# A change to a kernel

A Trainium2 kernel in raw Bass for eight cores. Each change is traced through the code before it is run; then its result is given, and at the end why.

## The inputs

The reference program's inputs, by name, type and shape, before any split over the cores:

~~~text
L0_attn_x: float32 [16, 256, 128]
L0_attn_w_q: float32 [128, 1024]
L0_attn_w_k: float32 [128, 1024]
L0_attn_w_v: float32 [128, 2048]
L0_attn_w_a: float32 [128, 16]
L0_attn_w_b: float32 [128, 16]
L0_attn_w_g: float32 [128, 2048]
L0_attn_w_out: float32 [2048, 128]
L0_attn_A_log: float32 [16]
L0_attn_dt_bias: float32 [16]
L0_attn_conv_q: float32 [1024, 4]
L0_attn_conv_k: float32 [1024, 4]
L0_attn_conv_v: float32 [2048, 4]
L0_attn_norm_w: float32 [128]
L0_ffn_gate_w: float32 [8, 128]
L0_ffn_wg: float32 [8, 128, 176]
L0_ffn_wu: float32 [8, 128, 176]
L0_ffn_wd: float32 [8, 176, 128]
L0_ffn_swg: float32 [128, 352]
L0_ffn_swu: float32 [128, 352]
L0_ffn_swd: float32 [352, 128]
~~~

## The kernel

This version passes the check below. Parts that the changes do not touch are left out, as marked.

~~~python
from contextlib import ExitStack
import concourse.bass as bass
from concourse import mybir
F32 = mybir.dt.float32
I32 = mybir.dt.int32
BF16 = mybir.dt.bfloat16
ALU = mybir.AluOpType
ACT = mybir.ActivationFunctionType
AX_X = mybir.AxisListType.X
CORES = 8
P = 128
HEADS = 16
DK = 64
DV = 128
TAPS = 4
SEQS = 2
PARTS = 2
TILES = SEQS * PARTS
SEQ = PARTS * P
TOKS = SEQS * SEQ
HALF_TOKS = SEQS * P
UNITS = 4
UH = HEADS // UNITS
PAIRS = UH * TILES
SUB = 32
SUBS = P // SUB
HALF = P // 2
EXPERTS = 8
INTER = 176
# ... lines 30 to 38 stand in the diff
Q_SCALE = DK ** -0.5
NO_DECAY = -(2.0 ** 15)
C_ID, C_LE, C_GT, C_IND = 0, P, 2 * P, 3 * P
C_END = C_IND + SUB
ORDER = {
    "sync": """
        sub_out.0 sub_out.1 sub_in.0 sub_out.2 sub_out.3 sub_done.0 sub_in.1 blocks.0 blocks.1 sub_done.1
        blocks.2 blocks.3 experts_in store.0 store.1""",
    "tensor": """
        open>0 proj.0.0>1 ab>2 proj.0.1>3 proj.0.2>4 proj.0.3>5 proj.1.0>6 vproj.0.0>7 proj.1.1>0 vproj.0.1>2
        proj.1.2>1 vproj.0.2>3 proj.1.3>4 vproj.0.3>5 proj.2.0>6 proj.2.1>7 proj.2.2>0 norms.0>1 proj.2.3>2
        normsT.0>4 proj.3.0>1 decay.0.0>6 proj.3.1>4 decay.0.1>3 decay.0.2>6 decay.0.3>3 norms.1>7 decay.1.0>6
# ... lines 51 to 71 left out
    "scalar": """
# ... lines 73 to 82 left out
        vsilu.2.0 vsilu.2.1 W64.2.1 Y32.3 vt.2.0 vt.2.1 vt.2.2 TY.3 vt.2.3 turn.1.1 Y64.3.0 vproj.3.0 y.2.0
        vproj.3.1 Y64.3.1 vproj.3.2 state.2 vproj.3.3 vsilu.3.0 o.2.0 squares.2.0 vsilu.3.1 WY.3 y.2.1 vt.3.0
        W64.3.0 vt.3.1 o.2.1 y.3.0 squares.2.1 W64.3.1 vt.3.2 state.3 vt.3.3 o.3.0 gate.3.0 squares.3.0 gate.3.1
        turn.2.0 gate.3.2 turn.2.1 gate.3.3 y.3.1 o.3.1 turn.3.0 squares.3.1 hT.0 up.0.0.0 logits.0 up.0.0.1
        turn.3.1 up.0.0.2 up.0.1.0 up.0.1.1 up.0.1.2 up.0.2.0 up.0.2.1 up.0.2.2 up.0.3.0 hT.1 up.0.3.1 up.0.3.2
        logits.1 up.0.4.0 up.0.4.1 up.0.4.2 up.1.0.0 up.1.0.1 up.1.0.2 up.1.1.0 up.1.1.1 up.1.1.2 up.1.2.0
        up.1.2.1 up.1.2.2 up.1.3.0 up.1.3.1 up.1.3.2 up.1.4.0 up.1.4.1 up.1.4.2""",
    "vector": """
        open ab conv.0.0 conv.0.1 log_decays.0 conv.0.2 log_decays.1 conv.0.3 log_decays.2 conv.1.0 log_decays.3
# ... lines 92 to 143 stand in the diff
    for word in ORDER[engine].split():
        name, *at = word.split(">")[0].split(".")
        out.append((name, *map(int, at)))
    return out
def banks_of():
    return [[int(b) for b in word.split(">")[1]] for word in ORDER["tensor"].split()]
def fills_of(step):
    what, *at = step
    by_parity = {"kk": 1, "qk": 1, "y": 1, "o": 1, "turn": 1, "ks": 0, "qs": 0}
    if what == "open":
# ... lines 154 to 159 left out
def build_layer(nc, x, w_q, w_k, w_v, w_a, w_b, w_g, w_out, A_log, dt_bias, conv_q, conv_k, conv_v,
# ... lines 161 to 164 left out
    place, bank_of, before, held = {}, {}, {}, {}
# ... lines 166 to 173 left out
    with ExitStack() as ctx:
        def sb(name, shape, dt=F32):
            return ctx.enter_context(nc.sbuf_tensor(name, shape, dt))
        def sem(name):
            return ctx.enter_context(nc.semaphore(name))
# ... lines 179 to 201 left out
        xin = sb("xin", [P, TILES, P])
        xn = sb("xn", [P, TILES, P])
# ... lines 204 to 215 left out
        ktok = [t[:, :, :].rearrange("p m (h d) -> p m h d", h=2) for t in (xn, sb("ktok", [P, 4, P]))]
# ... lines 217 to 227 left out
        hT = xT
        wexp = sb("wexp", [P, TILES, EXPERTS])
        sub_in = nc.dram_tensor("sub_in", (UNITS, PAIRS, SUBS, SUB, SUB), F32, kind="Internal").ap()
        sub_out = nc.dram_tensor("sub_out", (2, UNITS, PAIRS, SUBS, SUB, SUB), F32, kind="Internal").ap()
        def rows(name, n=HEADS):
            return sb(name, [P, TILES, n])[:, :, :]
        early = state[:, 0].rearrange("p m d -> p (m d)")
        ab_arg, ab_exp = (early[:, i * TILES * 2 * HEADS:(i + 1) * TILES * 2 * HEADS].rearrange("p (c n) -> p c n", c=TILES) for i in range(2))
# ... lines 236 to 248 stand in the diff
        def bank(*key):
            return banks[bank_of[key]]
        filled = {k: sem(f"{k}_filled") for k in kinds}
        read = {k: sem(f"{k}_read") for k in kinds}
        def await_fill(eng, *key):
            eng.wait_ge(filled[key[0]], place[key])
        def await_read(eng, *key):
            eng.wait_ge(read[key[0]], place[key])
        x_in, ab_in, small_in, con_in, qk0_in, qk_in, v0_in, gate_in, o_in, route_in = (
            sem(n) for n in ("x_in", "ab_in", "small_in", "con_in", "qk0_in", "qk_in", "v0_in", "gate_in",
                             "o_in", "route_in"))
        up_in, down_in = sem("up_in"), sem("down_in")
        decay_row_ready, x_normed, ab_args, ab_exps, g_ready = (
            sem(n) for n in ("decay_row_ready", "x_normed", "ab_args", "ab_exps", "g_ready"))
        proj_tap, vproj_tap, gm_ready, bars_ready, conv_done, vconv_done = (
            sem(n) for n in ("proj_tap", "vproj_tap", "gm_ready", "bars_ready", "conv_done", "vconv_done"))
        k_silu, q_silu, k_squares, q_squares, v_silu = (
            sem(n) for n in ("k_silu", "q_silu", "k_squares", "q_squares", "v_silu"))
        m_ready, r_ready, sub_stored, sub_loaded, inv_solved, inv_stored = (
            sem(n) for n in ("m_ready", "r_ready", "sub_stored", "sub_loaded", "inv_solved", "inv_stored"))
        blocks_in, right_in = ([sem(f"{n}{i}") for i in range(2)] for n in ("blocks_in", "right_in"))
        t_zeroed, kscaled, gamma_negated, o_squared, gated, w_o_scaled, units_set, neg_b_ready, weighed = (
            sem(n) for n in ("t_zeroed", "kscaled", "gamma_negated", "o_squared", "gated", "w_o_scaled", "units_set", "neg_b_ready", "weighed"))
# ... lines 272 to 278 stand in the diff
            return v.unsqueeze(3).broadcast_to([P, v.shape[1], v.shape[2], n])
        def by_pair(v):
            return v.rearrange("p (s k) t -> p s k t", s=SEQS)
        def flat(v):
            return v.rearrange("p m t -> p (m t)")
        def by_seq(v):
            return v.rearrange("p (s t) -> p s t", s=SEQS)
        def of_part(t, part):
            return t[:, SEQS * part:SEQS * (part + 1)]
        def tok_cols(part, seq):
            return slice(SEQ * seq + P * part, SEQ * seq + P * (part + 1))
# ... lines 290 to 294 left out
        with nc.Block() as block:
            @block.sync
            def _(sp):
                sp.dma_start(xin[:, 0::SEQS, :], x[0].rearrange("(c p) d -> p c d", p=P)).then_inc(x_in, 16)
# ... lines 299 to 307 left out
                sp.dma_start(taps_v[:, :, :], conv_v.rearrange("(j p) w -> p j w", p=P)).then_inc(v0_in, 16)
# ... lines 309 to 313 left out
                def sub_out_step(u):
                    await_read(sp, "kk", u, 1, 1)
# ... lines 316 to 318 left out
                def sub_in_step(pair):
                    sp.wait_ge(sub_stored, 16 * SUBS * 2 * (pair + 1))
                    sp.dma_start(sub_n[pair], sub_in[2 * pair:2 * pair + 2].rearrange("u g b s t -> (u g b) s t")).then_inc(sub_loaded, 16)
                def sub_done_step(pair):
                    for m, t in ((0, sub_w[pair]), (1, sub_t[pair])):
                        sp.wait_ge(inv_solved, 2 * pair + m + 1)
                        sp.dma_start(sub_out[m, 2 * pair:2 * pair + 2].rearrange("u g b s t -> (u g b) s t"), t).then_inc(inv_stored, 16)
# ... lines 326 to 335 left out
                def experts_in():
# ... lines 337 to 339 left out
                    await_fill(sp, "vproj", UNITS - 1, 3)
                    sp.dma_start(w_up2[:, 0:EXPERTS * INTER].rearrange("p (e i) -> p e i", e=EXPERTS), wu.rearrange("e h i -> h e i")).then_inc(up_in, 16)
                    sp.dma_start(w_up2[:, EXPERTS * INTER:], swu).then_inc(up_in, 16)
                    await_fill(sp, "gate", UNITS - 1, TILES - 1)
# ... lines 344 to 350 left out
                def store(h):
                    await_read(sp, "down", h, EXPERTS // 2, 1)
                    sp.dma_start(out.rearrange("s (c p) d -> p c s d", p=P)[:, h], xin[:, SEQS * h:SEQS * (h + 1), :]).then_inc(stored, 16)
                mine = {"experts_in": experts_in, "store": store, "sub_out": sub_out_step, "sub_in": sub_in_step, "sub_done": sub_done_step, "blocks": blocks_step}
# ... lines 355 to 359 left out
            def _(pe):
# ... lines 361 to 363 left out
                def claim(*key):
                    if key in before:
                        await_read(pe, *before[key])
                def open_step():
                    pe.wait_ge(warm_up_set, 1)
                    zeros = flat(y64[:, 0:P // HALF, :])
                    for _ in range(WARM_UPS):
                        mm(bank("xT")[:, 0:P], zeros, zeros)
                    pe.wait_ge(con_in, 16)
                    for c in range(TILES):
                        pe.wait_ge(x_normed, c + 1)
                        last = T.transpose(bank("xT")[:, tok_cols(c // SEQS, c % SEQS)], xn[:, c, :], ident)
                    last.then_inc(filled["xT"], 1)
                def ab_():
                    claim("ab")
                    pe.wait_ge(ab_in, 32)
                    await_read(pe, "xT")
                    for c in range(TILES):
                        last = mm(bank("ab")[:, 2 * HEADS * c:2 * HEADS * (c + 1)], xT[:, tok_cols(c // SEQS, c % SEQS)], w_ab[:, :])
                    last.then_inc(filled["ab"], 1)
                def gam():
                    claim("gam")
                    pe.wait_ge(g_ready, 1)
                    mm(bank("gam")[:, 0:SEQS * HEADS], le_mask, g_tok[:, SEQS:, :]).then_inc(filled["gam"], 1)
                def proj(u, i):
                    claim("proj", u, i)
                    pe.wait_ge(*((qk0_in, 64) if u == 0 else (qk_in, 32)))
                    await_read(pe, "xT")
                    at = (HEADS * DK if i < 2 else 0) + UH * DK * u + P * (i % 2)
                    mm(bank("proj", u, i)[:, :], w_qk[:, at:at + P], xT[:, :]).then_inc(filled["proj"], 1)
                def decay(u, g):
# ... lines 395 to 399 left out
                    mm(bank("decay", u, g)[:, :], ident16, bars16[:, :].unsqueeze(1).broadcast_to([P, 4, P]),
                       start=False).then_inc(filled["decay"], 1)
                def norms(u):
# ... lines 403 to 406 left out
                    last.then_inc(filled["norms"], 1)
                def normsT(u):
                    claim("normsT", u)
                    await_read(pe, "norms", u)
                    for c in range(TILES):
                        last = T.transpose(bank("normsT", u)[:, P * c:P * (c + 1)], squares_of(u)[:, 0, tok_cols(c // SEQS, c % SEQS)], ident)
                    last.then_inc(filled["normsT"], 1)
# ... lines 414 to 423 left out
                def kk(u, part):
                    pe.wait_ge(k_silu, u + 1)
                    both_parities(("kk", u, part), u, part, lambda par, seq, k2, m: (head_T(u, k2, par, part, seq),) * 2)
                def qk(u, part):
# ... lines 428 to 435 left out
                def vt(u, g):
# ... lines 437 to 441 left out
                    last.then_inc(filled["vt"], 1)
                def gate(u, c):
                    claim("gate", u, c)
                    pe.wait_ge(gate_in, 16)
                    mm(bank("gate", u, c)[:, :], xT[:, tok_cols(c // SEQS, c % SEQS)],
                       w_gate[:, UH * DV * u:UH * DV * (u + 1)]).then_inc(filled["gate"], 1)
# ... lines 448 to 455 left out
                def TY(u):
                    claim("TY", u)
                    pe.wait_ge(blocks_in[u % 2], 16 * 5 * (u // 2 + 1))
                    await_read(pe, "Y32", u)
# ... lines 460 to 463 left out
                def WY(u):
                    claim("WY", u)
                    pe.wait_ge(blocks_in[u % 2], 16 * 5 * (u // 2 + 1))
                    await_read(pe, "Y32", u)
# ... lines 468 to 473 left out
                def Y64(u, h):
                    claim("Y64", u, h)
                    await_read(pe, "TY", u)
# ... lines 477 to 480 left out
                def W64(u, h):
                    claim("W64", u, h)
                    await_read(pe, "Y64", u, h)
                    await_read(pe, "WY", u)
# ... lines 485 to 487 left out
                def ktok_(u):
# ... lines 489 to 491 left out
                    last.then_inc(filled["ktok"], 1)
                def y(u, part):
                    await_read(pe, "W64", u, part)
# ... lines 495 to 533 left out
                def attn(u, part):
# ... lines 535 to 541 left out
                    last.then_inc(filled["attn"], 1)
                def hidden_T(h):
# ... lines 544 to 547 left out
                    for seq in range(SEQS):
                        pe.wait_ge(h_normed, SEQS * h + seq + 1)
                        last = T.transpose(bank("hT", h)[:, P * seq:P * (seq + 1)], xn[:, SEQS * h + seq, :], ident)
                    last.then_inc(filled["hT"], 1)
                def logits(h):
                    claim("logits", h)
                    pe.wait_ge(route_in, 16)
                    await_read(pe, "hT", h)
# ... lines 556 to 558 left out
                    last.then_inc(filled["logits"], 1)
                def up(h, i, j):
                    pe.wait_ge(up_in, 64)
                    await_read(pe, "hT", h)
# ... lines 563 to 577 left out
                    last.then_inc(filled["up"], 1)
                def down(h, i):
                    pe.wait_ge(down_in, 16 * 6)
                    pe.wait_ge(down_zeroed, 1)
                    await_read(pe, "up", h, i, 2)
# ... lines 583 to 586 left out
                    for seq in range(SEQS):
# ... lines 588 to 595 left out
                        for e in range(2):
                            r = slice(HALF * e, HALF * (e + 1))
                            last = mm(bank("down", h, i, e)[:, t], z[r, 2, t], w_down[r, n, 2, :], start=False)
                            if seq == SEQS - 1:
                                last.then_inc(filled["down"], 1)
                    if i == 0:
                        last.then_inc(filled["down"], 1)
                mine = {"open": open_step, "ab": ab_, "gam": gam, "proj": proj, "decay": decay, "norms": norms, "normsT": normsT, "kk": kk, "qk": qk, "vproj": vproj,
# ... lines 604 to 610 left out
            def _(act):
                A = nc.scalar
                act.dma_start(xin[:, 1::SEQS, :], x[1].rearrange("(c p) d -> p c d", p=P)).then_inc(x_in, 16)
# ... lines 614 to 619 left out
                def open_step():
                    await_fill(act, "xT")
                    A.activation(xT[:, :], bank("xT")[:, :], ACT.Copy).then_inc(read["xT"], 1)
# ... lines 623 to 625 left out
                def gam():
                    await_fill(act, "gam")
                    A.activation(gamma.rearrange("p s h -> p (s h)"), bank("gam")[:, 0:SEQS * HEADS], ACT.Exp).then_inc(read["gam"], 1)
# ... lines 629 to 635 left out
                def decay_exp(u, g):
                    await_fill(act, "decay", u, g)
                    A.activation(flat(eb[:, u, g]), bank("decay", u, g)[:, :], ACT.Exp).then_inc(read["decay"], 1)
                def copy_norms(u):
                    await_fill(act, "norms", u)
                    A.activation(squares_of(u)[:, 0, :], bank("norms", u)[:, :], ACT.Copy).then_inc(read["norms"], 1)
# ... lines 642 to 647 left out
                def newest_taps_v(u, i):
# ... lines 649 to 651 left out
                    A.activation(vT[:, i, :], bank("vproj", u, i)[:, :], ACT.Copy,
                                 scale=taps_v[:, UH * u + i, TAPS - 1:TAPS]).then_inc(vproj_tap, 1)
# ... lines 654 to 657 left out
                def copy_v(u, g):
                    await_fill(act, "vt", u, g)
                    A.activation(flat(vr[:, u % 2, g]), bank("vt", u, g)[:, :], ACT.Copy).then_inc(read["vt"], 1)
# ... lines 661 to 704 left out
                def squares(u, part):
                    for par in range(2):
                        g = 2 * part + par
                        if part:
                            await_read(act, "qs", u, par)
                        else:
                            await_read(act, "o", u, 0, par)
# ... lines 712 to 724 left out
                def route_exp(h):
                    await_read(act, "logits", h)
                    A.activation(of_part(rt[1], h), of_part(rt[0], h), ACT.Exp).then_inc(route_exps, 1)
                def silu_up(h, i, j):
                    m = place["up", h, i, j] - 1
                    rows_ = min(P, SHARED - P * j) if i == 0 else P
                    await_fill(act, "up", h, i, j)
                    if m >= 4:
                        act.wait_ge(read["up"], m - 3)
                    A.activation(silu_of[0:rows_, m % 4, :], bank("up", h, i, j)[0:rows_, 0:HALF_TOKS], ACT.Silu).then_inc(up_silu, 1)
                mine = {"open": open_step, "ab": ab_, "gam": gam, "proj": newest_taps_qk, "decay": decay_exp,
# ... lines 736 to 743 left out
            def _(dve):
                V = nc.vector
                steps = [0]
                def link(ins):
                    steps[0] += 1
                    ins.then_inc(dve_step, 1)
                    dve.wait_ge(dve_step, steps[0])
                chain = {}
                def chain_wait(name):
                    if name in chain:
                        dve.wait_ge(dve_step, chain[name])
                def chain_mark(name, ins):
# ... lines 756 to 774 stand in the diff
                    steps[0] += TILES
                    dve.wait_ge(dve_step, steps[0])
                    for c in range(TILES):
# ... lines 778 to 786 stand in the diff
                    return v.unsqueeze(1).broadcast_to([P, TILES, HEADS])
                def open_step():
                    for e in range(EXPERTS):
                        V.memset(rank_row[:, e:e + 1], float(EXPERTS - e))
                    dve.wait_ge(x_in, 16 * SEQS)
                    layernorm()
                def decay_args():
                    dve.wait_ge(decay_row_ready, 1)
                    link(V.tensor_scalar(decay_row[:, :], decay_row[:, :], -1.0, None, ALU.mult))
                    await_fill(dve, "ab")
                    ab = bank("ab")[:, 0:TILES * 2 * HEADS].rearrange("p (c n) -> p c n", c=TILES)
                    link(V.tensor_tensor(lin, ab[:, :, 0:HEADS], every_tile(dt_row[:, :]), ALU.add))
                    V.tensor_copy(ab_arg[:, :, HEADS:], ab[:, :, HEADS:]).then_inc(read["ab"], 1)
                    V.scalar_tensor_tensor(out=ab_arg[:, :, 0:HEADS], in0=lin, scalar=-1.0, in1=lin, op0=ALU.mult,
                                           op1=ALU.max).then_inc(ab_args, 1)
                def log_decays(k):
# ... lines 803 to 805 left out
                    chain_wait("log_decays")
                    def series(n):
                        return lambda: V.scalar_tensor_tensor(out=t3, in0=t3, scalar=1.0 / n, in1=t2, op0=ALU.add, op1=ALU.mult)
                    ins = [
# ... lines 810 to 822 left out
                    if k == 15:
                        ins.then_inc(g_ready, 1)
                    else:
                        chain_mark("log_decays", ins)
                def conv(what, u, i, dst, t, tap_done):
# ... lines 828 to 830 left out
                    for d in range(2, TAPS):
                        ins = V.scalar_tensor_tensor(out=dst[:, :, d:], in0=src[:, :, 0:SEQ - d], scalar=t[:, TAPS - 1 - d:TAPS - d],
# ... lines 833 to 835 left out
                    ins.then_inc(read[what], 1)
                def conv_qk(u, i):
                    conv("proj", u, i, qkT[:, u, i, :], (taps_k if i < 2 else taps_q)[:, 2 * u + i % 2, :], proj_tap)
                def conv_v(u, i):
                    conv("vproj", u, i, vT[:, i, :], taps_v[:, UH * u + i, :], vproj_tap)
                def of_unit(t, u):
                    return t[:, :, UH * u:UH * (u + 1)]
                def norms(u):
                    await_fill(dve, "normsT", u)
                    z = z_qk[:, u]
                    V.tensor_scalar(z.rearrange("p c (i h) -> p c i h", h=2),
# ... lines 847 to 853 stand in the diff
                    V.scalar_tensor_tensor(out=of_unit(neg_b, u), in0=rk, scalar=-1.0, in1=of_unit(beta_tok, u),
                                           op0=ALU.mult, op1=ALU.mult).then_inc(neg_b_ready, 1)
                def kk(u, part):
                    for par in range(2):
                        g = 2 * part + par
# ... lines 859 to 875 stand in the diff
                def solve(pair, j, k):
                    rows_, cols = j + 1, SUB - 1 - j
                    n, w = sub_n[pair], sub_w[pair]
                    prod = sub_t[pair].rearrange("p a b -> p (a b)")[:, 0:rows_ * cols].rearrange("p (a b) -> p a b", a=rows_)
                    if j == 0 and k == 0:
                        dve.wait_ge(units_set, 2 * pair + 2)
                        dve.wait_ge(sub_loaded, 16 * (pair + 1))
                    chain_wait(f"solve{pair}")
                    if k == 0:
                        chain_mark(f"solve{pair}", V.tensor_tensor(prod, w[:, 0:rows_, j].unsqueeze(2).broadcast_to([P, rows_, cols]),
                                                                   n[:, j, j + 1:].unsqueeze(1).broadcast_to([P, rows_, cols]), ALU.mult))
                        return
                    ins = V.tensor_tensor(w[:, 0:rows_, j + 1:], w[:, 0:rows_, j + 1:], prod, ALU.add)
                    if j < SUB - 2:
                        chain_mark(f"solve{pair}", ins)
                    else:
                        ins.then_inc(inv_solved, 1)
                def sub_done(pair):
                    dve.wait_ge(inv_solved, 2 * pair + 1)
                    V.tensor_copy(sub_t[pair], sub_w[pair].rearrange("p a b -> p b a")).then_inc(inv_solved, 1)
                def qk(u, part):
# ... lines 897 to 902 left out
                    for par in range(2):
                        e = flat(eb[:, u, 2 * part + par])
                        await_fill(dve, "qk", u, part, par)
                        V.scalar_tensor_tensor(out=e, in0=bank("qk", u, part, par)[:, :], scalar=-1.0, in1=e, op0=ALU.mult,
                                               op1=ALU.mult).then_inc(read["qk"], 1)
                def ktok_use(u):
                    dve.wait_ge(kscaled, 2 * u + 2)
                    await_fill(dve, "ktok", u)
                    V.tensor_tensor(ktok[u % 2].rearrange("p m h d -> p (m h) d"),
                                    bank("ktok", u)[:, :].rearrange("p (n d) -> p n d", d=DK),
                                    kscale[:, u].rearrange("p s h -> p (s h)").unsqueeze(2).broadcast_to([P, 2 * UH, DK]),
                                    ALU.mult).then_inc(read["ktok"], 1)
                def from_state(what, u, t):
                    for par in range(2):
# ... lines 917 to 921 left out
                        else:
                            await_read(dve, "o", u, 1, par)
# ... lines 924 to 929 left out
                def sums(u, part):
                    dve.wait_ge(o_squared, 2 * u + part + 1)
                    dve.wait_ge(q_floor, u + 1)
                    V.scalar_tensor_tensor(out=of_part(o_z[:, u], part), in0=of_part(o_ssq[:, u], part), scalar=1.0 / DV,
                                           in1=of_part(z_qk[:, u, :, UH:], part), op0=ALU.mult, op1=ALU.add).then_inc(o_z_ready, 1)
                def gating(u, part):
                    for par in range(2):
                        g = 2 * part + par
                        await_read(dve, "gate", u, SEQS * part + 1)
                        dve.wait_ge(o_fac_ready, 2 * u + part + 1)
                        for m, (seq, k2) in enumerate(pairs_of):
                            h = 2 * k2 + par
                            v = vr[:, u % 2, g, m, :]
                            last = V.scalar_tensor_tensor(out=v, in0=v, scalar=o_fac[:, u, SEQS * part + seq, h:h + 1],
                                                          in1=sgate[:, u % 2, g, m, :], op0=ALU.mult, op1=ALU.mult)
                        last.then_inc(gated, 1)
                def attn(u, part):
                    await_fill(dve, "attn", u, part)
                    if u:
                        await_read(dve, "attn", u - 1, part)
                    to = flat(of_part(xin, part))
# ... lines 951 to 958 stand in the diff
                            ins = V.bn_stats(stats[:, c, :], xin[:, c, :])
                    elif k == 1:
# ... lines 961 to 972 stand in the diff
                    return v.unsqueeze(2).broadcast_to([P, SEQS, EXPERTS])
                def logits(h, k):
                    top = of_part(rtmax, h)
                    scores = bank("logits", h)[:, 0:SEQS * EXPERTS].rearrange("p (c e) -> p c e", c=SEQS)
                    if k == 0:
                        await_fill(dve, "logits", h)
                        chain_mark("route", V.tensor_reduce(out=top, in_=scores, axis=AX_X, op=ALU.max))
                    else:
                        chain_wait("route")
                        V.tensor_tensor(of_part(rt[0], h), scores, over_experts(top), ALU.subtract).then_inc(read["logits"], 1)
                def route(h, k):
# ... lines 984 to 988 left out
                    chain_wait("route")
# ... lines 990 to 1004 left out
                def up(h, i, j):
                    m = place["up", h, i, j] - 1
                    rows_ = min(P, SHARED - P * j) if i == 0 else P
                    await_fill(dve, "up", h, i, j)
                    dve.wait_ge(up_silu, m + 1)
                    if i >= 2:
                        await_fill(dve, "down", h, i - 2, min(i - 2, 1))
                    V.tensor_tensor(z_of[0:rows_, h, i % 2, j, :], bank("up", h, i, j)[0:rows_, HALF_TOKS:], silu_of[0:rows_, m % 4, :],
                                    ALU.mult).then_inc(read["up"], 1)
                def down(h, i):
                    if i == 0:
                        await_fill(dve, "down", h, i, 0)
                        to = flat(of_part(xin, h))
                        V.tensor_tensor(to, bank("down", h, i, 0)[:, 0:HALF_TOKS], to, ALU.add).then_inc(read["down"], 1)
                        return
                    chain_wait("route")
                    for e in range(2):
                        await_fill(dve, "down", h, i, e)
                        dve.wait_ge(read["down"], place["down", h, i, e] - 1)
                        for seq in range(SEQS):
                            c = SEQS * h + seq
                            n = 2 * (i - 1) + e
# ... lines 1027 to 1033 stand in the diff
                        "gating": gating, "attn": attn, "hnorm": hidden_norm, "logits": logits, "route": route, "up": up, "down": down}
                for what, *at in steps_of("vector"):
                    if what in mine:
                        mine[what](*at)
            @block.gpsimd
            def _(pool):
                G = nc.gpsimd
                G.memset(y64[:, 0:P // HALF, :], 0.0).then_inc(warm_up_set, 1)
                pool.wait_ge(con_in, 16)
# ... lines 1043 to 1050 stand in the diff
                    G.memset(sub_w[pair], 0.0).then_inc(units_set, 1)
                    pool.wait_ge(units_set, 2 * pair + 1)
                    G.memset(sub_w[pair].rearrange("p a b -> p (a b)")[:, 0:area:SUB + 1], 1.0).then_inc(units_set, 1)
                def gam():
                    await_read(pool, "gam")
                    G.tensor_scalar(neg_gamma, gamma, -1.0, None, ALU.mult).then_inc(gamma_negated, 1)
                def experts_in():
                    await_fill(pool, "gate", UNITS - 1, TILES - 1)
                    pool.wait_ge(r_ready, 4 * UNITS)
                    for lo in (0, HALF):
                        last = G.memset(w_down[lo:lo + HALF - REST, 0:EXPERTS // 2, 2, :], 0.0)
                    last.then_inc(down_zeroed, 1)
                def gm_step(u, g):
# ... lines 1064 to 1066 left out
                    if n > 2:
                        pool.wait_ge(filled["decay"], n - 2)
# ... lines 1069 to 1071 left out
                def add_tap(dst, buffer, done):
                    dst, src = by_seq(dst), by_seq(buffer)
                    G.tensor_tensor(dst[:, :, 1:], dst[:, :, 1:], src[:, :, 0:SEQ - 1], ALU.add).then_inc(done, 1)
                def conv_add(u, i):
                    await_read(pool, "proj", u, i)
                    add_tap(qkT[:, u, i, :], squares_of(u)[:, i, :], conv_done)
                def vconv_add(u, i):
                    await_read(pool, "vproj", u, i)
                    add_tap(vT[:, i, :], flat(vr[:, u % 2, i]), vconv_done)
                def weigh(u, g):
                    pool.wait_ge(neg_b_ready, u + 1)
                    await_read(pool, "decay", u, g)
                    e = by_pair(eb[:, u, g])
                    G.tensor_tensor(e, e, over_cols(at_unit(neg_b, u, g // 2, g % 2), P), ALU.mult).then_inc(weighed, 1)
                def lengthen(u, g):
                    part, par = g // 2, g % 2
                    await_read(pool, "vt", u, g)
# ... lines 1089 to 1100 stand in the diff
def layout_constants():
    import numpy as np
    i = np.arange(P)[:, None]
    j = np.arange(P)[None, :]
    parts = [i == j, i <= j, i > j, i // HALF == np.arange(SUB)[None, :]]
    return np.ascontiguousarray(np.concatenate(parts, axis=1).astype(np.float32))
_INS = ["L0_attn_x", "L0_attn_w_q", "L0_attn_w_k", "L0_attn_w_v", "L0_attn_w_a", "L0_attn_w_b", "L0_attn_w_g",
        "L0_attn_w_out", "L0_attn_A_log", "L0_attn_dt_bias", "L0_attn_conv_q", "L0_attn_conv_k", "L0_attn_conv_v",
# ... lines 1109 to 1132 left out
~~~

## The check

Each version is built for the chip and then run in the instruction-level simulator with its race detector on. The run must end, and the outputs must be finite and agree with the reference within bounds. A version can fail by a data race, a semaphore race, a deadlock, NaN or inf, wrong values, a read of memory that it has not written, or a refusal by the build. The simulator fills memory that was never written with NaN and refuses most reads of bytes that still belong to an earlier tile.

## Change 1, to the kernel above

~~~diff
--- before.py
+++ after.py
@@ -30,9 +30,7 @@
 REST = INTER - P
 SHARED = 2 * INTER
 HID = EXPERTS * INTER + SHARED
-RSQRT_STEPS = 11
 WARM_UPS = 16
-RSQRT_MAGIC = float(0x5F3759DF)
 LN_EPS = 1e-5
 L2_EPS = 1e-6
 RMS_EPS = 1e-5
@@ -92,52 +90,49 @@
         vconv.0.0 log_decays.4 w_o log_decays.5 conv.1.1 log_decays.6 log_decays.7 log_decays.8 log_decays.9
         log_decays.10 log_decays.11 log_decays.12 conv.1.2 log_decays.13 vconv.0.1 log_decays.14 conv.1.3
         log_decays.15 log_decays.16 log_decays.17 log_decays.18 conv.2.0 normsT.0 vconv.0.2 conv.2.1 conv.2.2
-        conv.2.3 normsT.1 conv.3.0 factor.0.0 conv.3.1 kk.0.0 conv.3.2 kk.0.1 vconv.0.3 kk.1.0 factor.0.1 factor.0.2
-        factor.0.3 kk.1.1 factor.0.4 qk.0.0 factor.0.5 ktok.0 factor.0.6 factor.0.7 factor.0.8 qk.0.1 conv.3.3
-        factor.0.9 factor.0.10 factor.0.11 solve.0.0.0 solve.0.0.1 solve.0.1.0 solve.0.1.1 solve.0.2.0 solve.0.2.1
-        solve.0.3.0 solve.0.3.1 solve.0.4.0 solve.0.4.1 solve.0.5.0 solve.0.5.1 solve.0.6.0 solve.0.6.1 solve.0.7.0
-        solve.0.7.1 solve.0.8.0 solve.0.8.1 solve.0.9.0 solve.0.9.1 solve.0.10.0 solve.0.10.1 solve.0.11.0
-        solve.0.11.1 solve.0.12.0 solve.0.12.1 solve.0.13.0 solve.0.13.1 solve.0.14.0 solve.0.14.1 solve.0.15.0
-        solve.0.15.1 solve.0.16.0 solve.0.16.1 solve.0.17.0 solve.0.17.1 solve.0.18.0 solve.0.18.1 solve.0.19.0
-        normsT.2 solve.0.19.1 solve.0.20.0 solve.0.20.1 solve.0.21.0 solve.0.21.1 solve.0.22.0 solve.0.22.1 kk.2.0
-        solve.0.23.0 solve.0.23.1 kk.2.1 solve.0.24.0 solve.0.24.1 solve.0.25.0 normsT.3 solve.0.25.1 factor.1.0
-        solve.0.26.0 factor.1.1 solve.0.26.1 factor.1.2 solve.0.27.0 factor.1.3 solve.0.27.1 vconv.1.0 solve.0.28.0
-        kk.3.0 solve.0.28.1 factor.1.4 solve.0.29.0 vconv.1.1 solve.0.29.1 factor.1.5 solve.0.30.0 kk.3.1
-        solve.0.30.1 vconv.1.2 sub_done.0 qk.1.0 vconv.1.3 qk.1.1 ktok.1 qk.2.0 solve.1.0.0 factor.1.6 solve.1.0.1
-        factor.1.7 solve.1.1.0 factor.1.8 solve.1.1.1 qk.2.1 solve.1.2.0 factor.1.9 solve.1.2.1 factor.1.10
-        solve.1.3.0 qk.3.0 solve.1.3.1 solve.1.4.0 factor.1.11 solve.1.4.1 solve.1.5.0 solve.1.5.1 solve.1.6.0
-        solve.1.6.1 solve.1.7.0 solve.1.7.1 solve.1.8.0 solve.1.8.1 solve.1.9.0 solve.1.9.1 solve.1.10.0
-        solve.1.10.1 solve.1.11.0 solve.1.11.1 solve.1.12.0 solve.1.12.1 solve.1.13.0 solve.1.13.1 solve.1.14.0
-        solve.1.14.1 solve.1.15.0 solve.1.15.1 solve.1.16.0 solve.1.16.1 solve.1.17.0 solve.1.17.1 solve.1.18.0
-        solve.1.18.1 solve.1.19.0 solve.1.19.1 solve.1.20.0 solve.1.20.1 solve.1.21.0 solve.1.21.1 solve.1.22.0
-        solve.1.22.1 solve.1.23.0 qk.3.1 solve.1.23.1 solve.1.24.0 solve.1.24.1 solve.1.25.0 solve.1.25.1
-        solve.1.26.0 solve.1.26.1 solve.1.27.0 solve.1.27.1 solve.1.28.0 solve.1.28.1 solve.1.29.0 ks.0 ktok.2
-        solve.1.29.1 sums.0.0 solve.1.30.0 solve.1.30.1 sub_done.1 gating.0.0 qs.0 ks.1 sums.0.1 attn.0.0 gating.0.1
-        sums.1.0 qs.1 vconv.2.0 attn.0.1 gating.1.0 sums.1.1 vconv.2.1 vconv.2.2 vconv.2.3 attn.1.0 gating.1.1
-        ktok.3 vconv.3.0 vconv.3.1 vconv.3.2 vconv.3.3 ks.2 attn.1.1 sums.2.0 gating.2.0 qs.2 sums.2.1 gating.2.1
-        ks.3 sums.3.0 attn.2.0 gating.3.0 attn.2.1 qs.3 attn.3.0 hnorm.0.0 hnorm.0.1 hnorm.0.2 hnorm.0.3 hnorm.0.4
-        hnorm.0.5 hnorm.0.6 hnorm.0.7 hnorm.0.8 sums.3.1 hnorm.0.9 hnorm.0.10 hnorm.0.11 hnorm.0.12 hnorm.0.13
-        hnorm.0.14 gating.3.1 up.0.0.0 logits.0.0 logits.0.1 route.0.0 route.0.1 route.0.2 route.0.3 route.0.4
-        route.0.5 route.0.6 up.0.0.1 route.0.7 route.0.8 route.0.9 route.0.10 up.0.0.2 route.0.11 up.0.1.0
-        route.0.12 up.0.1.1 route.0.13 route.0.14 attn.3.1 route.0.15 hnorm.1.0 route.0.16 hnorm.1.1 route.0.17
-        hnorm.1.2 up.0.1.2 route.0.18 hnorm.1.3 route.0.19 hnorm.1.4 down.0.0 hnorm.1.5 hnorm.1.6 hnorm.1.7
-        hnorm.1.8 up.0.2.0 hnorm.1.9 hnorm.1.10 hnorm.1.11 hnorm.1.12 down.0.1 hnorm.1.13 up.0.2.1 hnorm.1.14
-        up.0.2.2 up.0.3.0 logits.1.0 up.0.3.1 logits.1.1 up.0.3.2 down.0.2 route.1.0 route.1.1 route.1.2 route.1.3
-        route.1.4 route.1.5 down.0.3 up.0.4.0 route.1.6 up.0.4.1 route.1.7 route.1.8 up.0.4.2 route.1.9 route.1.10
-        up.1.0.0 route.1.11 route.1.12 route.1.13 up.1.0.1 route.1.14 route.1.15 route.1.16 route.1.17 down.0.4
-        route.1.18 up.1.0.2 route.1.19 up.1.1.0 up.1.1.1 down.1.0 up.1.1.2 up.1.2.0 up.1.2.1 down.1.1 up.1.2.2
-        up.1.3.0 up.1.3.1 down.1.2 up.1.3.2 up.1.4.0 up.1.4.1 down.1.3 up.1.4.2 down.1.4""",
+        conv.2.3 normsT.1 conv.3.0 conv.3.1 kk.0.0 conv.3.2 kk.0.1 vconv.0.3 kk.1.0 kk.1.1 qk.0.0 ktok.0 qk.0.1
+        conv.3.3 solve.0.0.0 solve.0.0.1 solve.0.1.0 solve.0.1.1 solve.0.2.0 solve.0.2.1 solve.0.3.0 solve.0.3.1
+        solve.0.4.0 solve.0.4.1 solve.0.5.0 solve.0.5.1 solve.0.6.0 solve.0.6.1 solve.0.7.0 solve.0.7.1 solve.0.8.0
+        solve.0.8.1 solve.0.9.0 solve.0.9.1 solve.0.10.0 solve.0.10.1 solve.0.11.0 solve.0.11.1 solve.0.12.0
+        solve.0.12.1 solve.0.13.0 solve.0.13.1 solve.0.14.0 solve.0.14.1 solve.0.15.0 solve.0.15.1 solve.0.16.0
+        solve.0.16.1 solve.0.17.0 solve.0.17.1 solve.0.18.0 solve.0.18.1 solve.0.19.0 normsT.2 solve.0.19.1
+        solve.0.20.0 solve.0.20.1 solve.0.21.0 solve.0.21.1 solve.0.22.0 solve.0.22.1 kk.2.0 solve.0.23.0
+        solve.0.23.1 kk.2.1 solve.0.24.0 solve.0.24.1 solve.0.25.0 normsT.3 solve.0.25.1 solve.0.26.0 solve.0.26.1
+        solve.0.27.0 solve.0.27.1 vconv.1.0 solve.0.28.0 kk.3.0 solve.0.28.1 solve.0.29.0 vconv.1.1 solve.0.29.1
+        solve.0.30.0 kk.3.1 solve.0.30.1 vconv.1.2 sub_done.0 qk.1.0 vconv.1.3 qk.1.1 ktok.1 qk.2.0 solve.1.0.0
+        solve.1.0.1 solve.1.1.0 solve.1.1.1 qk.2.1 solve.1.2.0 solve.1.2.1 solve.1.3.0 qk.3.0 solve.1.3.1
+        solve.1.4.0 solve.1.4.1 solve.1.5.0 solve.1.5.1 solve.1.6.0 solve.1.6.1 solve.1.7.0 solve.1.7.1 solve.1.8.0
+        solve.1.8.1 solve.1.9.0 solve.1.9.1 solve.1.10.0 solve.1.10.1 solve.1.11.0 solve.1.11.1 solve.1.12.0
+        solve.1.12.1 solve.1.13.0 solve.1.13.1 solve.1.14.0 solve.1.14.1 solve.1.15.0 solve.1.15.1 solve.1.16.0
+        solve.1.16.1 solve.1.17.0 solve.1.17.1 solve.1.18.0 solve.1.18.1 solve.1.19.0 solve.1.19.1 solve.1.20.0
+        solve.1.20.1 solve.1.21.0 solve.1.21.1 solve.1.22.0 solve.1.22.1 solve.1.23.0 qk.3.1 solve.1.23.1
+        solve.1.24.0 solve.1.24.1 solve.1.25.0 solve.1.25.1 solve.1.26.0 solve.1.26.1 solve.1.27.0 solve.1.27.1
+        solve.1.28.0 solve.1.28.1 solve.1.29.0 ks.0 ktok.2 solve.1.29.1 sums.0.0 solve.1.30.0 solve.1.30.1
+        sub_done.1 gating.0.0 qs.0 ks.1 sums.0.1 attn.0.0 gating.0.1 sums.1.0 qs.1 vconv.2.0 attn.0.1 gating.1.0
+        sums.1.1 vconv.2.1 vconv.2.2 vconv.2.3 attn.1.0 gating.1.1 ktok.3 vconv.3.0 vconv.3.1 vconv.3.2 vconv.3.3
+        ks.2 attn.1.1 sums.2.0 gating.2.0 qs.2 sums.2.1 gating.2.1 ks.3 sums.3.0 attn.2.0 gating.3.0 attn.2.1 qs.3
+        attn.3.0 hnorm.0.0 hnorm.0.1 hnorm.0.2 sums.3.1 hnorm.0.12 hnorm.0.3 gating.3.1 up.0.0.0 logits.0.0
+        logits.0.1 route.0.0 route.0.1 route.0.2 route.0.3 route.0.4 route.0.5 route.0.6 up.0.0.1 route.0.7
+        route.0.8 route.0.9 route.0.10 up.0.0.2 route.0.11 up.0.1.0 route.0.12 up.0.1.1 route.0.13 route.0.14
+        attn.3.1 route.0.15 hnorm.1.0 route.0.16 hnorm.1.1 route.0.17 hnorm.1.2 up.0.1.2 route.0.18 route.0.19
+        down.0.0 up.0.2.0 hnorm.1.12 down.0.1 up.0.2.1 hnorm.1.3 up.0.2.2 up.0.3.0 logits.1.0 up.0.3.1 logits.1.1
+        up.0.3.2 down.0.2 route.1.0 route.1.1 route.1.2 route.1.3 route.1.4 route.1.5 down.0.3 up.0.4.0 route.1.6
+        up.0.4.1 route.1.7 route.1.8 up.0.4.2 route.1.9 route.1.10 up.1.0.0 route.1.11 route.1.12 route.1.13
+        up.1.0.1 route.1.14 route.1.15 route.1.16 route.1.17 down.0.4 route.1.18 up.1.0.2 route.1.19 up.1.1.0
+        up.1.1.1 down.1.0 up.1.1.2 up.1.2.0 up.1.2.1 down.1.1 up.1.2.2 up.1.3.0 up.1.3.1 down.1.2 up.1.3.2 up.1.4.0
+        up.1.4.1 down.1.3 up.1.4.2 down.1.4""",
     "gpsimd": """
-        set_units.0 conv_add.0.0 conv_add.0.1 conv_add.0.2 conv_add.0.3 conv_add.1.0 vconv_add.0.0 conv_add.1.1
+        open set_units.0 conv_add.0.0 conv_add.0.1 conv_add.0.2 conv_add.0.3 conv_add.1.0 vconv_add.0.0 conv_add.1.1
         conv_add.1.2 vconv_add.0.1 conv_add.1.3 decay.0.0 decay.0.1 conv_add.2.0 decay.0.2 vconv_add.0.2 decay.0.3
         weigh.0.0 decay.1.0 weigh.0.1 decay.1.1 weigh.0.2 decay.1.2 weigh.0.3 decay.1.3 weigh.1.0 conv_add.2.1
         weigh.1.1 conv_add.2.2 weigh.1.2 conv_add.2.3 weigh.1.3 decay.2.0 conv_add.3.0 decay.2.1 vconv_add.0.3
-        decay.2.2 conv_add.3.1 decay.2.3 conv_add.3.2 set_units.1 decay.3.0 conv_add.3.3 decay.3.1 decay.3.2 vt.0.0
-        decay.3.3 gam vt.0.1 weigh.2.0 weigh.2.1 weigh.2.2 weigh.2.3 vt.0.2 weigh.3.0 weigh.3.1 vt.0.3 weigh.3.2
-        vconv_add.1.0 weigh.3.3 vconv_add.1.1 vconv_add.1.2 vconv_add.1.3 vt.1.0 vt.1.1 vt.1.2 vt.1.3 root.0.0
-        root.0.1 root.1.0 vconv_add.2.0 vconv_add.2.1 vconv_add.2.2 vconv_add.2.3 root.1.1 vt.2.0 vt.2.1 vt.2.2
-        vt.2.3 vconv_add.3.0 vconv_add.3.1 vconv_add.3.2 vconv_add.3.3 vt.3.0 vt.3.1 root.2.0 vt.3.2 vt.3.3 root.2.1
-        experts_in root.3.0 root.3.1""",
+        decay.2.2 conv_add.3.1 decay.2.3 conv_add.3.2 set_units.1 decay.3.0 conv_add.3.3 decay.3.1 decay.3.2
+        k_root.0 vt.0.0 decay.3.3 gam k_root.1 vt.0.1 weigh.2.0 weigh.2.1 weigh.2.2 weigh.2.3 vt.0.2 k_root.2
+        weigh.3.0 weigh.3.1 vt.0.3 weigh.3.2 vconv_add.1.0 weigh.3.3 k_root.3 vconv_add.1.1 vconv_add.1.2
+        vconv_add.1.3 vt.1.0 vt.1.1 vt.1.2 vt.1.3 o_root.0.0 o_root.0.1 o_root.1.0 vconv_add.2.0 vconv_add.2.1
+        vconv_add.2.2 vconv_add.2.3 o_root.1.1 vt.2.0 vt.2.1 vt.2.2 vt.2.3 vconv_add.3.0 vconv_add.3.1 vconv_add.3.2
+        vconv_add.3.3 vt.3.0 vt.3.1 o_root.2.0 vt.3.2 vt.3.3 o_root.2.1 experts_in o_root.3.0 hnorm.0 o_root.3.1
+        hnorm.1""",
 }
 def steps_of(engine):
     out = []
@@ -236,13 +231,13 @@
         lin, t1, t2, t3 = (early[:, i * TILES * HEADS:(i + 1) * TILES * HEADS].rearrange("p (c n) -> p c n", c=TILES) for i in range(4, 8))
         g_tok, beta_tok, m_tok, neg_b = (rows(n) for n in ("g_tok", "beta_tok", "m_tok", "neg_b"))
         z_qk = sb("z_qk", [P, UNITS, TILES, 2 * UH])
-        rs_k, tmp_k = (sb(n, [P, UNITS, TILES, UH]) for n in ("rs_k", "tmp_k"))
-        minus_half = sb("minus_half", [P, SEQS, UH])[:, :, :]
+        r_k = sb("r_k", [P, UNITS, TILES, UH])
+        halves = sb("halves", [P, 2, TILES, UH])
         gamma, neg_gamma = (sb(n, [P, SEQS, HEADS])[:, :, :] for n in ("gamma", "neg_gamma"))
         o_ssq, o_fac, o_z = (sb(n, [P, UNITS, TILES, UH]) for n in ("o_ssq", "o_fac", "o_z"))
         stats = sb("stats", [P, TILES, 6])
         mv = sb("mv", [P, TILES, 2])
-        ln_tmp = sb("ln_tmp", [P, 3, TILES])
+        var, rstd = (sb(n, [P, TILES])[:, :] for n in ("var", "rstd"))
         rt = [early[:, i * TILES * EXPERTS:(i + 1) * TILES * EXPERTS].rearrange("p (c e) -> p c e", c=TILES) for i in range(6)]
         rtmax, rtsum = sb("rtmax", [P, TILES])[:, :], sb("rtsum", [P, TILES])[:, :]
         banks = [ctx.enter_context(nc.psum_tensor(f"bank{i}", [P, TOKS], F32)) for i in range(8)]
@@ -272,7 +267,7 @@
         h_normed, route_exps, up_silu, down_zeroed, warm_up_set, stored = (
             sem(n) for n in ("h_normed", "route_exps", "up_silu", "down_zeroed", "warm_up_set", "stored"))
         dve_step = sem("dve_step")
-        q_floor, o_z_ready, o_fac_ready, half_set = (sem(n) for n in ("q_floor", "o_z_ready", "o_fac_ready", "half_set"))
+        q_floor, o_z_ready, o_fac_ready, half_set, var_ready, rstd_ready = (sem(n) for n in ("q_floor", "o_z_ready", "o_fac_ready", "half_set", "var_ready", "rstd_ready"))
         def at_unit(t, u, part, par):
             return t[:, SEQS * part:SEQS * (part + 1), UH * u + par:UH * (u + 1):2]
         def over_cols(v, n):
@@ -756,19 +751,6 @@
                     steps[0] += 1
                     chain[name] = steps[0]
                     ins.then_inc(dve_step, 1)
-                def rsqrt_step(y, z, tmp, k):
-                    if k == 0:
-                        return V.tensor_scalar(tmp.bitcast(I32), z.bitcast(I32), 1, None, ALU.logical_shift_right)
-                    if k == 1:
-                        return V.tensor_scalar(y.bitcast(I32), tmp.bitcast(I32), -1.0, RSQRT_MAGIC, ALU.mult, ALU.add)
-                    if k % 3 == 2:
-                        return V.tensor_tensor(tmp, y, y, ALU.mult)
-                    if k % 3 == 0:
-                        return V.scalar_tensor_tensor(out=tmp, in0=tmp, scalar=-0.5, in1=z, op0=ALU.mult, op1=ALU.mult)
-                    return V.scalar_tensor_tensor(out=y, in0=tmp, scalar=1.5, in1=y, op0=ALU.add, op1=ALU.mult)
-                def rsqrt(y, z, tmp):
-                    for k in range(RSQRT_STEPS):
-                        link(rsqrt_step(y, z, tmp, k))
                 def layernorm():
                     for c in range(TILES):
                         V.bn_stats(stats[:, c, :], xin[:, c, :]).then_inc(dve_step, 1)
@@ -778,9 +760,8 @@
                         V.bn_aggr(mv[:, c, :], stats[:, c, :]).then_inc(dve_step, 1)
                     steps[0] += TILES
                     dve.wait_ge(dve_step, steps[0])
-                    var, rstd, tmp = (ln_tmp[:, i, :] for i in range(3))
-                    link(V.tensor_scalar(var, mv[:, :, 1], LN_EPS, None, ALU.add))
-                    rsqrt(rstd, var, tmp)
+                    V.tensor_scalar(var, mv[:, :, 1], LN_EPS, None, ALU.add).then_inc(var_ready, 1)
+                    dve.wait_ge(rstd_ready, 1)
                     for c in range(TILES):
                         V.tensor_scalar(xn[:, c, :], xin[:, c, :], mv[:, c, 0:1], rstd[:, c:c + 1], ALU.subtract, ALU.mult).then_inc(x_normed, 1)
                 def every_tile(v):
@@ -847,7 +828,7 @@
                                     bank("normsT", u)[:, :].rearrange("p (c i r) -> p c i r", c=TILES, i=4)[:, :, :, 0:2], L2_EPS, None,
                                     ALU.add).then_inc(read["normsT"], 1)
                     await_read(dve, "normsT", u)
-                    rk = tmp_k[:, u]
+                    rk = r_k[:, u]
                     V.tensor_scalar(z[:, :, UH:], z[:, :, UH:], RMS_EPS / Q_SCALE ** 2, None, ALU.mult).then_inc(q_floor, 1)
                     link(V.reciprocal(rk, z[:, :, 0:UH]))
                     chain_wait("log_decays")
@@ -859,17 +840,6 @@
                         await_fill(dve, "kk", u, part, par)
                         dve.wait_ge(weighed, 4 * u + g + 1)
                         V.tensor_tensor(flat(nt[:, u, g]), bank("kk", u, part, par)[:, :], flat(eb[:, u, g]), ALU.mult).then_inc(read["kk"], 1)
-                def factor(pair, k):
-                    units = slice(2 * pair, 2 * pair + 2)
-                    z, rs, tmp = z_qk[:, units, :, 0:UH], rs_k[:, units], tmp_k[:, units]
-                    if k == 0:
-                        dve.wait_ge(neg_b_ready, 2 * pair + 2)
-                    chain_wait("factor")
-                    if k < RSQRT_STEPS:
-                        chain_mark("factor", rsqrt_step(rs, z, tmp, k))
-                    else:
-                        for u in (2 * pair, 2 * pair + 1):
-                            V.tensor_tensor(of_unit(m_tok, u), z_qk[:, u, :, 0:UH], rs_k[:, u], ALU.mult).then_inc(m_ready, 1)
                 def scale_w_o():
                     dve.wait_ge(o_in, 32)
                     V.tensor_scalar(w_o[:, :, :], w_o[:, :, :], norm_col[:, 0:1], None, ALU.mult).then_inc(w_o_scaled, 1)
@@ -951,8 +921,8 @@
                     V.tensor_tensor(to, bank("attn", u, part)[:, 0:HALF_TOKS], to, ALU.add).then_inc(read["attn"], 1)
                 def hidden_norm(h, k):
                     tiles = range(SEQS * h, SEQS * (h + 1))
-                    var, rstd, tmp = (ln_tmp[:, i, SEQS * h:SEQS * (h + 1)] for i in range(3))
-                    chain_wait("ln")
+                    if k < 3:
+                        chain_wait("ln")
                     if k == 0:
                         await_read(dve, "attn", UNITS - 1, h)
                         for c in tiles:
@@ -961,12 +931,12 @@
                         for c in tiles:
                             ins = V.bn_aggr(mv[:, c, :], stats[:, c, :])
                     elif k == 2:
-                        ins = V.tensor_scalar(var, of_part(mv, h)[:, :, 1], LN_EPS, None, ALU.add)
-                    elif k < RSQRT_STEPS + 3:
-                        ins = rsqrt_step(rstd, var, tmp, k - 3)
+                        V.tensor_scalar(var[:, SEQS * h:SEQS * (h + 1)], of_part(mv, h)[:, :, 1], LN_EPS, None, ALU.add).then_inc(var_ready, 1)
+                        return
                     else:
+                        dve.wait_ge(rstd_ready, h + 2)
                         for c in tiles:
-                            V.tensor_scalar(xn[:, c, :], xin[:, c, :], mv[:, c, 0:1], ln_tmp[:, 1, c:c + 1], ALU.subtract, ALU.mult).then_inc(h_normed, 1)
+                            V.tensor_scalar(xn[:, c, :], xin[:, c, :], mv[:, c, 0:1], rstd[:, c:c + 1], ALU.subtract, ALU.mult).then_inc(h_normed, 1)
                         return
                     chain_mark("ln", ins)
                 def over_experts(v):
@@ -1027,7 +997,7 @@
                             last = V.scalar_tensor_tensor(out=xin[:, c, :], in0=bank("down", h, i, e)[:, P * seq:P * (seq + 1)],
                                                           scalar=wexp[:, c, n:n + 1], in1=xin[:, c, :], op0=ALU.mult, op1=ALU.add)
                         last.then_inc(read["down"], 1)
-                mine = {"open": open_step, "ab": decay_args, "log_decays": log_decays, "conv": conv_qk, "vconv": conv_v, "normsT": norms, "factor": factor,
+                mine = {"open": open_step, "ab": decay_args, "log_decays": log_decays, "conv": conv_qk, "vconv": conv_v, "normsT": norms,
                         "kk": kk, "w_o": scale_w_o, "solve": solve, "sub_done": sub_done,
                         "qk": qk, "ktok": ktok_use, "ks": lambda u: from_state("ks", u, neg_gamma),
                         "qs": lambda u: from_state("qs", u, gamma), "sums": sums,
@@ -1043,8 +1013,6 @@
                 G.tensor_copy(ident16[:, :], ident).then_inc(bars_ready, 1)
                 G.tensor_scalar(bars16[:, :], gt_mask, NO_DECAY, None, ALU.mult).then_inc(bars_ready, 1)
                 G.memset(tinv[0:SUB, :, :, SUB:HALF], 0.0).then_inc(t_zeroed, 1)
-                G.memset(minus_half, -0.5).then_inc(half_set, 1)
-                pool.wait_ge(half_set, 1)
                 def set_units(pair):
                     if pair:
                         await_read(pool, "proj", UNITS - 1, 3)
@@ -1089,12 +1057,22 @@
                     pool.wait_ge(m_ready, u + 1)
                     v = by_pair(vr[:, u % 2, g])
                     G.tensor_tensor(v, v, over_cols(at_unit(m_tok, u, part, par), DV), ALU.mult).then_inc(r_ready, 1)
-                def root(u, part):
+                def o_root(u, part):
+                    pool.wait_ge(o_z_ready, 2 * u + part + 1)
                     if (u, part) == (3, 0):
                         pool.wait_ge(down_zeroed, 1)
-                    pool.wait_ge(o_z_ready, 2 * u + part + 1)
-                    G.tensor_tensor(of_part(o_fac[:, u], part), of_part(o_z[:, u], part), minus_half, ALU.pow).then_inc(o_fac_ready, 1)
-                mine = {"root": root, "set_units": set_units, "gam": gam, "experts_in": experts_in, "decay": gm_step, "weigh": weigh, "conv_add": conv_add, "vconv_add": vconv_add, "vt": lengthen}
+                    G.tensor_tensor(of_part(o_fac[:, u], part), of_part(o_z[:, u], part), halves[:, 0, 0:SEQS], ALU.pow).then_inc(o_fac_ready, 1)
+                def k_root(u):
+                    await_read(pool, "normsT", u)
+                    G.tensor_tensor(m_tok[:, :, UH * u:UH * (u + 1)], z_qk[:, u, :, 0:UH], halves[:, 1], ALU.pow).then_inc(m_ready, 1)
+                def x_root(n, tiles):
+                    pool.wait_ge(var_ready, n)
+                    G.tensor_tensor(rstd[:, tiles], var[:, tiles], halves[:, 0, 0, 0:tiles.stop - tiles.start], ALU.pow).then_inc(rstd_ready, 1)
+                def open_step():
+                    x_root(1, slice(0, TILES))
+                def hnorm(h):
+                    x_root(h + 2, slice(SEQS * h, SEQS * (h + 1)))
+                mine = {"open": open_step, "hnorm": hnorm, "k_root": k_root, "o_root": o_root, "set_units": set_units, "gam": gam, "experts_in": experts_in, "decay": gm_step, "weigh": weigh, "conv_add": conv_add, "vconv_add": vconv_add, "vt": lengthen}
                 for what, *at in steps_of("gpsimd"):
                     if what in mine:
                         mine[what](*at)
~~~

### Trace

1. Hunks in order.
- The constants `RSQRT_STEPS` and `RSQRT_MAGIC` go.
- The vector order loses `factor.*` and most `hnorm.*` words. The gpsimd order gains `open`, `k_root.*` and `hnorm.*`, and `root` becomes `o_root`.
- `rs_k`, `tmp_k`, `minus_half` and `ln_tmp` go. `r_k`, `halves` [P, 2, TILES, UH], `var` and `rstd` [P, TILES] come.
- Semaphores `var_ready` and `rstd_ready` come; `half_set` stays declared.
- The vector `rsqrt_step` and `rsqrt` go. `layernorm` hands `var` to gpsimd and waits for `rstd`.
- `norms` uses `r_k`. `factor` goes.
- `hidden_norm` has branches k = 0, 1, 2 and else; `mine` loses `factor`.
- In gpsimd the memset of `minus_half` and its wait go.
- `root` becomes `o_root`, with `k_root`, `x_root`, `open_step` and `hnorm` added.

2. Does any name left behind break the build? `rsqrt` was called in `layernorm`, `factor` and `hidden_norm`, and all three are changed. `tmp_k` had its printed uses in `norms` and `factor`, both changed. `ln_tmp[:, 1, c:c + 1]` became `rstd[:, c:c + 1]`. The order words `open`, `hnorm`, `k_root` and `o_root` are all keys of the new gpsimd `mine`. No printed reference dangles.

3. Space. Per partition, `rs_k` and `tmp_k` were 4*4*4*4 = 256 bytes each, `minus_half` 32, `ln_tmp` 48. New: `r_k` 256, `halves` 2*4*4*4 = 128, `var` and `rstd` 16 each. The sum falls from 592 to 416 bytes before padding, so space is no concern.

4. Operand shapes and engine. In `x_root(1, slice(0, 4))`, `var[:, 0:4]` is [P, 4] and `halves[:, 0, 0, 0:4]` is [P, 4]. For h = 1, the slice is 2:4 and `halves[:, 0, 0, 0:2]` is [P, 2]. In `k_root`, `m_tok[:, :, 4u:4u+4]`, `z_qk[:, u, :, 0:4]` and `halves[:, 1]` are each [P, 4, 4]. In `o_root`, `of_part` gives [P, 2, 4] and `halves[:, 0, 0:2]` matches. All are SBUF, so the Trainium skill's rule that GpSimd has no PSUM access is kept. `ALU.pow` on tensors was already the form of the old `root`.

5. Opening handshake. Vector runs `.then_inc(var_ready, 1)` and then `dve.wait_ge(rstd_ready, 1)`. Gpsimd first does `y64`, waits `con_in`, writes the masks and `tinv`, then `open` waits `var_ready` >= 1 and increments `rstd_ready`. Vector needs only `x_in` and its own steps before `var_ready`. No cycle appears, and the link after `var` is replaced by the cross-engine pair.

6. Who writes `halves` before gpsimd reads it? The old exponent came from `G.memset(minus_half, -0.5).then_inc(half_set, 1)` followed by `pool.wait_ge(half_set, 1)`. Both are removed. The plus lines naming `halves` are its allocation, `halves[:, 0, 0:SEQS]` in `o_root`, `halves[:, 1]` in `k_root` and `halves[:, 0, 0, 0:tiles.stop - tiles.start]` in `x_root`. Three are reads and one is the allocation. Could an omitted line write it? The buffer is new in this diff, so unchanged omitted code has no such tensor to write, and omitted old lines did not change. `half_set` now has no increment and no wait among the altered lines. The tensor is therefore never initialised.

7. First trip of that read: gpsimd `open` calls `x_root(1, slice(0, 4))`. It reads four fp32 words of `halves` per partition as the exponent of `var`. Those words hold the fill NaN, so `rstd[:, 0:4]` would be NaN and then `xn` in all four tiles. This lies before the first transpose, `proj` or `ab`. It happens on every schedule, since vector cannot pass `rstd_ready` >= 1 without it.

8. Exponent values for the other readers. The old `factor` formed `m_tok` as z * rsqrt(z), that is z to the +0.5, while the layer norm and `o_root` need -0.5. Plane 1 would need +0.5 and plane 0 would need -0.5; neither is written.

9. `k_root` waits. `await_read(pool, "normsT", u)` covers the write of `z`. The later `q_floor` write touches `z[:, :, UH:]`, disjoint from 0:UH. `m_ready` gets one increment per u, in order 0, 1, 2, 3, and `pool.wait_ge(m_ready, u + 1)` in `lengthen` is met: `k_root.0` stands before `vt.0.0`, `k_root.3` before `vt.1.0`. This closes.

10. `hidden_norm` words. The vector order holds `hnorm.0.0 hnorm.0.1 hnorm.0.2 sums.3.1 hnorm.0.12 hnorm.0.3`. With k = 12 the code reaches the else branch, normalises tiles 0 and 1 and increments `h_normed` twice. With k = 3 it reaches the same else branch again. `h_normed` becomes 4 after h = 0 instead of 2. `hidden_T(1)` waits `SEQS * h + seq + 1`, that is 3 and 4, already met before `hnorm.1.12` writes tiles 2 and 3. The PE transpose of tile 0, released at 1, may also overlap the rewrite by `hnorm.0.3`. Omitted lines 544 to 547 may hold other waits. This is a second, later fault, a race on `xn`.

11. Does the late handshake hang? `hnorm.0.12` waits `rstd_ready` >= 2. Gpsimd runs `experts_in o_root.3.0 hnorm.0`, with `var_ready` reaching 2 at `hnorm.0.2` and `sums.3.0` earlier. `o_root.3.1` needs `sums.3.1`, which precedes `hnorm.0.12`. `hnorm.1` needs `var_ready` 3 from `hnorm.1.2`, before `hnorm.1.12`. No deadlock.

12. Weighing. The uninitialised exponent in `halves` is certain and is met at the first layer norm. The doubled `hnorm` else branch comes near the end of the kernel and can only be met afterwards. The first failure is forecast as a read of memory never written, with NaN as its direct consequence if the simulator reports it only by value.

Verdict before the run: it reads memory that it has not written, or goes out of bounds (chance of passing: 2 in 100).

### Result

The version read memory that it had not written, or went out of bounds.

~~~text
RuntimeError: Attempt to read data for sbuf tensor halves (id: 45) accessed memory that's uninitialized
~~~

## Trying a fix

Step 6 found this fault: `halves` (id 45) is the uninitialised tensor, read first by step 7's `x_root`. Plane 0 needs -0.5, plane 1 +0.5, both awaited before gpsimd `open`. The repeated `hnorm` words of step 10 go too, restoring two `h_normed` counts per half.

~~~diff
--- before.py
+++ after.py
@@ -112,9 +112,9 @@
         sums.1.1 vconv.2.1 vconv.2.2 vconv.2.3 attn.1.0 gating.1.1 ktok.3 vconv.3.0 vconv.3.1 vconv.3.2 vconv.3.3
         ks.2 attn.1.1 sums.2.0 gating.2.0 qs.2 sums.2.1 gating.2.1 ks.3 sums.3.0 attn.2.0 gating.3.0 attn.2.1 qs.3
-        attn.3.0 hnorm.0.0 hnorm.0.1 hnorm.0.2 sums.3.1 hnorm.0.12 hnorm.0.3 gating.3.1 up.0.0.0 logits.0.0
+        attn.3.0 hnorm.0.0 hnorm.0.1 hnorm.0.2 sums.3.1 hnorm.0.3 gating.3.1 up.0.0.0 logits.0.0
         logits.0.1 route.0.0 route.0.1 route.0.2 route.0.3 route.0.4 route.0.5 route.0.6 up.0.0.1 route.0.7
         route.0.8 route.0.9 route.0.10 up.0.0.2 route.0.11 up.0.1.0 route.0.12 up.0.1.1 route.0.13 route.0.14
         attn.3.1 route.0.15 hnorm.1.0 route.0.16 hnorm.1.1 route.0.17 hnorm.1.2 up.0.1.2 route.0.18 route.0.19
-        down.0.0 up.0.2.0 hnorm.1.12 down.0.1 up.0.2.1 hnorm.1.3 up.0.2.2 up.0.3.0 logits.1.0 up.0.3.1 logits.1.1
+        down.0.0 up.0.2.0 down.0.1 up.0.2.1 hnorm.1.3 up.0.2.2 up.0.3.0 logits.1.0 up.0.3.1 logits.1.1
         up.0.3.2 down.0.2 route.1.0 route.1.1 route.1.2 route.1.3 route.1.4 route.1.5 down.0.3 up.0.4.0 route.1.6
         up.0.4.1 route.1.7 route.1.8 up.0.4.2 route.1.9 route.1.10 up.1.0.0 route.1.11 route.1.12 route.1.13
@@ -1014,4 +1014,7 @@
                 G.tensor_scalar(bars16[:, :], gt_mask, NO_DECAY, None, ALU.mult).then_inc(bars_ready, 1)
                 G.memset(tinv[0:SUB, :, :, SUB:HALF], 0.0).then_inc(t_zeroed, 1)
+                G.memset(halves[:, 0], -0.5).then_inc(half_set, 1)
+                G.memset(halves[:, 1], 0.5).then_inc(half_set, 1)
+                pool.wait_ge(half_set, 2)
                 def set_units(pair):
                     if pair:
~~~

Two memsets write all of `halves`, and `half_set` >= 2 is reached before any power reads it, with no other engine involved. Each half then increments `h_normed` twice, matching the waits 1 to 4, and `rstd_ready` reaches 2 and 3 before the kept words need it. The remaining risk is an ordering fault around the new handshakes, such as a left-out reader or writer of shared rows, which the early stop hid. No printed line shows one. Chance of passing: 86 in 100.

The patched version passed the check.

The run confirms that the patched version passes the check; it was not run on a chip. The patch cures the fault: both planes of `halves` are written and awaited before `open`. It gives up no part of the change, and its wait stands where `pool.wait_ge(half_set, 1)` stood. The memsets could also stand beside that of `y64`, before the wait for `con_in`. Removing `hnorm.0.12` and `hnorm.1.12` was not tested alone, so step 10's race is not proven.

## Why change 1 failed

The rule is that a buffer needs a write before its first read, and it comes from the check's text and the message; the missing writer comes from the code. Before the change, the memset of `minus_half` and the wait on `half_set` protected the exponent read in `root`, now `o_root`; the reads in `k_root` and `x_root` are new. A chip would be harmed too: with no writer in the code, the exponent would be whatever SBUF held (not run).

The trace in hindsight. The forecast was right. Step 6 decided it, by listing the lines that name the buffer; step 7 found the first reader.

Step 2 is false in "`rsqrt` was called in `layernorm`, `factor` and `hidden_norm`": only `layernorm` called `rsqrt`, while the other two called `rsqrt_step`. Its conclusion stands, since all those calls are gone.

The result settles step 12's doubt: the read itself was refused. It says nothing of step 10's second fault, the doubled else branch, which rested partly on left-out lines 544 to 547. The patched version takes the doubled words out together with the first fault, so no run shows whether they would have failed by themselves.

To carry over. When a change brings in a new buffer, above all where it deletes the memset and the wait of an old one, list every line that names the new buffer and find its writer before the first read. When step numbers change meaning, check that each remaining order word still reaches its intended branch exactly once.
